# Inverted-bottleneck convolution followed by a four-direction selective scan over 8x8 windows

A Trainium2 kernel in raw Bass, and a series of changes to it. Each change is traced through the code, then its result is given.

The kernel works through image bands of 8 rows, and each `iteration` walks 48 scan slots, six channel tiles of eight state pairs each. In every slot the tensor engine broadcasts B and C into `psB` and `psC` and sums state products into `psY`, the scalar engine copies B out and makes `dA`, the GpSimd engine makes `dBu`, and the vector engine runs the scan and multiplies its states by C. After the setup, all other matmuls (the convolution block, projections, step sizes and norms) take turns in two side banks of PSUM, whose fills and reads are counted by `side_ready` and `side_read` against the totals from `SideBanks`. Cumulative semaphores with a few starting credits order the engines, and `last` drains the final chunk after the loop.

## The inputs

The reference program's inputs, by name, type and shape:

~~~text
x: float32 [32, 96, 56, 56]
L0_conv_w1: float32 [576, 96, 1, 1]
L0_conv_g1: float32 [576]
L0_conv_b1: float32 [576]
L0_conv_m1: float32 [576]
L0_conv_v1: float32 [576]
L0_conv_wd: float32 [576, 1, 3, 3]
L0_conv_g2: float32 [576]
L0_conv_b2: float32 [576]
L0_conv_m2: float32 [576]
L0_conv_v2: float32 [576]
L0_conv_w3: float32 [96, 576, 1, 1]
L0_conv_g3: float32 [96]
L0_conv_b3: float32 [96]
L0_conv_m3: float32 [96]
L0_conv_v3: float32 [96]
L1_conv_gamma: float32 [96]
L1_conv_beta: float32 [96]
L1_conv_alpha: float32 []
L1_conv_ln1_g: float32 [96]
L1_conv_ln1_b: float32 [96]
L1_conv_in_proj_w: float32 [96, 384]
L1_conv_conv_w: float32 [192, 1, 3, 3]
L1_conv_conv_b: float32 [192]
L1_conv_x_proj_w: float32 [4, 38, 192]
L1_conv_dt_w: float32 [4, 192, 6]
L1_conv_dt_b: float32 [4, 192]
L1_conv_A_logs: float32 [768, 16]
L1_conv_Ds: float32 [768]
L1_conv_outnorm_g: float32 [192]
L1_conv_outnorm_b: float32 [192]
L1_conv_out_proj_w: float32 [192, 96]
~~~

## The kernel

This version passes the check below. Parts that the changes do not touch are left out, as marked.

~~~python
import concourse.bass as bass
from concourse import mybir
from contextlib import ExitStack
import numpy as np
B, C, HW, WS = 32, 96, 56, 8
NWR = HW // WS
NP = WS * HW
WP = WS * WS
HALO = (WS + 2) * HW
HH = HALO // 2
CHUNKS = B * NWR
E6, MT = 6 * C, 5
DN, NS, K, DTR = 2 * C, 16, 4, C // 16
DB = DN - 128
TILES = 6
PAIRS = 8
SLOTS = TILES * PAIRS
XP = WS + 2
EPS = 1e-5
LN_SMALL = 2.0 ** -11
EXP_CAP = 2.0 ** 60
def rows_of(t):
    return min(128, E6 - 128 * t)
PACK = [("w1", E6), ("w3", MT * C), ("wd", MT * 9),
# ... lines 25 to 37 left out
PACKED = _at
SIDE = [("xp2", 1, 3), ("xp3", 1, 3), ("up0_0", 3, 4), ("up0_1", 4, 5), ("cenA", 5, 6), ("cenB", 5, 6),
# ... lines 40 to 47 left out
F_SIDE = ["cenA", "cenB", "varY", "outp"]
DT_SLOT = {int(name[2:]): slot for name, slot, _ in SIDE if name.startswith("dt")}
DT_TURN = {t: i for i, t in enumerate([3, 4, 5, 0, 1, 2])}
class SideBanks:
    def __init__(self, names, before):
        self.at = {x: (i % 2, i // 2) for i, x in enumerate(names)}
        self.per = [(len(names) + 1) // 2, len(names) // 2]
        self.before = before
    def bank(self, name):
        return self.at[name][0]
    def fills(self, name, n):
        bank, nth = self.at[name]
        return self.before[bank] + nth + 1 + self.per[bank] * n
    def after(self, n):
        return [self.before[i] + self.per[i] * n for i in range(2)]
def build(nc, x_dev, pack, mask, x1_dram, out):
    fp32, bf16 = mybir.dt.float32, mybir.dt.bfloat16
    ALU, ACT = mybir.AluOpType, mybir.ActivationFunctionType
    ctx = ExitStack()
    with ctx:
        def sb(name, shape, dt=fp32):
            return ctx.enter_context(nc.sbuf_tensor(name, shape, dt))
        def sem(name):
            return ctx.enter_context(nc.semaphore(name))
        W = sb("weights", [128, PACKED])
        def w(name, rows=128, a=0, n=None):
            at, width = COL[name]
            return W[0:rows, at + a:at + (width if n is None else a + n)]
# ... lines 76 to 79 left out
        Z = sb("zeroed_once", [128, sum(n for _, n in words)])
# ... lines 81 to 92 left out
        Q = z["Q"].bitcast(bf16).rearrange("p (k f) -> p k f", k=K)
# ... lines 94 to 104 left out
        A = sb("A", [128, TILES * NS])
# ... lines 106 to 139 left out
        psum = ctx.enter_context(nc.psum_tensor("psum", [128, 8, 512], fp32))
        psB, psC, psY, side = psum[:, 0:2, :], psum[:, 2:4, :], psum[:, 4:6, :], psum[:, 6:8, :]
        def win(ap):
            return ap.rearrange("p (w i j) -> p w i j", i=WS, j=WS)
        def turned(ap):
            return ap.rearrange("p (w i j) -> p w j i", i=WS, j=WS)
        def image_rows(ap):
            return ap.rearrange("p (i w j) -> p w i j", i=WS, j=WS)
        names = """packed zeroed_a zeroed_b folded_bn folded_ready ident_ready dsum inw_done seeded bn_ln bn_rs inb
            x_loaded mid_masked taps z2_made x1_made x1_stored stats_made aggregated rstd_ln rstd_made scale_made coef_made
            x1_loaded v_made eh_made e1h_made lh_made sgh_made h0_made lnx_made rs_made xn_made
            vz_made ez_made e1z_made lz_made sgz_made gate_made vu_made eu_made e1u_made lu_made sgu_made
            alphah_made resid_made u_made ut_made um_made
            f_made q_mid q_lo abs_made exp_made log_made poly0_made poly_made
            logsel_made logmax_made delta_made dtu_made
            b_bcast b_evac c_bcast da_made dbu_made scanned cmult reduced y_evac
            yas_made sy_made lny_made ry_made norm_made gated outs_made out_made out_stored rotated masks_in""".split()
        S = {x: sem(x) for x in names}
        side_ready = [sem("side_ready0"), sem("side_ready1")]
        side_read = [sem("side_read0"), sem("side_read1")]
        passed = {e: sem(f"passed_{i}") for i, e in enumerate((nc.tensor.engine, nc.vector.engine, nc.gpsimd.engine))}
        CREDIT = {"z2_made": 1, "scanned": 2, "dbu_made": 2, "cmult": 1, "delta_made": 2, "dtu_made": 2}
        sides_l0 = SideBanks(L0_SIDE, [0, 0])
        sides = SideBanks([x for x, _, _ in SIDE], sides_l0.after(NWR))
        sides_f = SideBanks(F_SIDE, sides.after(CHUNKS + 1))
        def wait_side(eng, ph, name, n):
            eng.wait_ge(side_ready[ph.bank(name)], ph.fills(name, n))
        def wait_read(eng, ph, name, n):
            eng.wait_ge(side_read[ph.bank(name)], ph.fills(name, n))
        def wait_apart(eng, semaphore, value):
            eng.wait_ge(semaphore, value)
            eng.sem_inc(passed[eng.engine], 1)
        def side_ps(ph, name, width=NP, rows=128):
            return side[0:rows, ph.bank(name), 0:width]
        def over_chunks(eng, l0_only, boundary, iteration, last):
# ... lines 175 to 186 left out
        def _(sp):
            sp.dma_start(W[:, :], pack).then_inc(S["packed"], 16)
            sp.dma_start(masks[:, :], mask).then_inc(S["masks_in"], 16)
            def load_x(m):
                sp.wait_ge(S["x1_made"], m)
                sp.dma_start(xin[:, :], x_dev[bass.ds(m, 1)].rearrange("a c f -> (a c) f")).then_inc(S["x_loaded"], 16)
            def store_x1(m):
                sp.wait_ge(S["x1_made"], m + 1)
                sp.dma_start(x1_dram[bass.ds(m, 1)].rearrange("a c f -> (a c) f"), x1o[:, :]).then_inc(S["x1_stored"], 16)
            def store_out(f):
                sp.wait_ge(S["out_made"], f + 1)
                sp.dma_start(out[bass.ds(f, 1)].rearrange("a c f -> (a c) f"), outb[:, :]).then_inc(S["out_stored"], 16)
            def l0_only(m, r):
                load_x(m)
                store_x1(m)
            def iteration(n, b, r):
                load_x(n + NWR)
                sp.wait_ge(S["x1_stored"], 16 * n + 16)
                sp.wait_ge(S["resid_made"], n)
                sp.dma_start(x1r[:, :], x1_dram[bass.ds(n, 1)].rearrange("a c f -> (a c) f")).then_inc(S["x1_loaded"], 16)
                store_out(n)
                sp.wait_ge(S["gated"], n + 1)
                sp.wait_ge(S["gate_made"], n)
                sp.dma_start(gateF[:, :, :], gateP[:, :, :]).then_inc(S["rotated"], 16)
                sp.dma_start(residF[0:C, :], residP[0:C, :]).then_inc(S["rotated"], 16)
                store_x1(n + NWR)
            def last(f):
                store_out(f)
            sp.wait_ge(S["packed"], 16)
            over_chunks(sp, l0_only, lambda b: None, iteration, last)
            sp.wait_ge(S["x1_stored"], 16 * (CHUNKS + 1 + NWR))
            sp.wait_ge(S["out_stored"], 16 * (CHUNKS + 2))
        @block.tensor
        def _(pe):
            mm = nc.tensor.matmul
            order = []
            def open_side(ph, name, n):
                pe.wait_ge(side_read[ph.bank(name)], ph.fills(name, n) - 1)
            def done_side(ph, name, ins):
                order.append(name)
                ins.then_inc(side_ready[ph.bank(name)], 1)
            def up(ph, m, n, t, half):
                if t == 0 and half == 0:
                    pe.wait_ge(S["x_loaded"], 16 * m + 16)
                name = f"up{t}_{half}"
                open_side(ph, name, n)
                done_side(ph, name, mm(side_ps(ph, name, HH, rows_of(t)), w("w1", C, 128 * t, rows_of(t)),
                                       xin[:, HH * half:HH * half + HH], start=True, stop=True))
            def down(ph, m, n):
                pe.wait_ge(S["z2_made"], 5 * m + 5 + CREDIT["z2_made"])
                open_side(ph, "down", n)
                for t in range(MT):
                    ins = mm(side_ps(ph, "down", NP, C), w("w3", rows_of(t), C * t, C), z2[0:rows_of(t), t, :],
                             start=t == 0, stop=t == MT - 1)
                done_side(ph, "down", ins)
            def project_x(n, k):
                name = f"xp{k}"
                if k == 0:
                    pe.wait_ge(S["u_made"], n + 1)
                if k == 1:
                    pe.wait_ge(S["ut_made"], n + 1)
                    pe.wait_ge(S["um_made"], n + 1)
                open_side(sides, name, n)
                lo, src = (0, uA) if k % 2 == 0 else (DB, uAT)
                mm(side_ps(sides, name), w("xpa", 128, 128 * k, 128), src, start=True, stop=False)
                at = COL["xpb"][0] + 128 * (k // 2)
                done_side(sides, name, mm(side_ps(sides, name), W[lo:lo + DB, at:at + 128], uM[lo:lo + DB, :],
                                          start=False, stop=True))
            def steps(n, t):
                name = f"dt{t}"
                if t in (0, 3):
                    pe.wait_ge(S["f_made"], 4 * n + (2 if t == 3 else 4))
                if t % 3 < 2:
                    open_side(sides, name, n)
                else:
                    wait_apart(pe, side_read[sides.bank(name)], sides.fills(name, n) - 1)
                k0 = 0 if t < 3 else 2
                if t % 3 < 2:
                    k = k0 + t % 3
                    ins = mm(side_ps(sides, name), w("dta", 64, 128 * k, 128), Fk[:, k % 2, :], start=True, stop=True)
                else:
                    ps = side[:, sides.bank(name), 0:NP]
                    mm(ps[0:DB], w("dtm", 64, DB * k0, DB), Fk[:, 0, :], start=True, stop=True)
                    ins = mm(ps[DB:128], w("dtm", 64, DB * (k0 + 1), DB), Fk[:, 1, :], start=True, stop=True)
                done_side(sides, name, ins)
            def one(ph, name, n, lhs, rhs, rows):
                open_side(ph, name, n)
                done_side(ph, name, mm(side_ps(ph, name, NP, rows), lhs, rhs, start=True, stop=True))
            def in_project(n, j):
                name = ("inA", "inB", "inZA", "inZB")[j]
                one(sides, name, n, w("inw", C, 128 * j, 128), sq[:, :], 128)
            def window_conv(n, name, diag, xp):
                open_side(sides, name, n)
                for tap in range(9):
                    di, dj = tap // 3, tap % 3
                    ins = mm(side_ps(sides, name), diag[:, tap, :], xp[:, :, di:di + WS, dj:dj + WS],
                             start=tap == 0, stop=tap == 8)
                done_side(sides, name, ins)
            def broadcast(p, first_row, ps, done):
                t, n0 = p // PAIRS, 2 * (p % PAIRS)
                k0 = 0 if t < 3 else 2
                for j in range(2):
                    row = first_row + n0 + j
                    if t % 3 < 2:
                        ins = mm(ps[:, j, 0:NP], sel[:, row, :], Q[:, k0 + t % 3, :], start=True, stop=True)
                    else:
                        mm(ps[0:DB, j, 0:NP], sel[:, row, 0:DB], Q[:, k0, :], start=True, stop=True)
                        ins = mm(ps[DB:128, j, 0:NP], sel[:, row, 0:DB], Q[:, k0 + 1, :], start=True, stop=True)
                ins.then_inc(done, 1)
            def scan_slot(n, p):
                s = SLOTS * n + p
                if p < SLOTS:
                    if p == 0:
                        pe.wait_ge(S["q_lo"], 4 * n)
                    if p == 24:
                        pe.wait_ge(S["q_lo"], 4 * n + 2)
                    pe.wait_ge(S["b_evac"], s)
                    broadcast(p, 0, psB, S["b_bcast"])
                c_and_sum(n, p)
            def c_and_sum(n, p):
                s = SLOTS * n + p
                pe.wait_ge(S["cmult"], s - 1 + CREDIT["cmult"])
                broadcast((p - 2) % SLOTS, NS, psC, S["c_bcast"])
                q = (p - 3) % SLOTS
                t = q // PAIRS
                if q % PAIRS == 0:
                    pe.wait_ge(S["y_evac"], 6 * n + t)
                for j in range(2):
                    ins = mm(psY[:, t % 2, 0:NP], w("ident"), hC[:, q % 2, NP * j:NP * j + NP],
                             start=q % PAIRS == 0 and j == 0, stop=q % PAIRS == PAIRS - 1 and j == 1)
                ins.then_inc(S["reduced"], 1)
            def center_y(ph, f, n, name, wa, wlo, whi, rows):
                if name == "cenA":
                    pe.wait_ge(S["yas_made"], f + 1)
                    pe.wait_ge(S["y_evac"], 6 * f + 1)
                open_side(ph, name, n)
                ps = side_ps(ph, name, NP, rows)
                mm(ps, wa, yAs, start=True, stop=False)
                mm(ps, wlo, ysM, start=False, stop=False)
                done_side(ph, name, mm(ps, whi, turned(ysM), start=False, stop=True))
            def var_y(ph, n):
                wait_read(pe, ph, "cenA", n)
                wait_read(pe, ph, "cenB", n)
                open_side(ph, "varY", n)
                mm(side_ps(ph, "varY"), w("one192"), sY[:, 0, :], start=True, stop=False)
                done_side(ph, "varY", mm(side_ps(ph, "varY"), w("one192", DB), sY[0:DB, 1, :], start=False, stop=True))
            def out_project(ph, f, n):
                pe.wait_ge(S["gated"], f + 1)
                open_side(ph, "outp", n)
                mm(side_ps(ph, "outp", NP, C), w("owa"), cY[:, 0, :], start=True, stop=False)
                done_side(ph, "outp", mm(side_ps(ph, "outp", NP, C), w("owb", DB), cY[0:DB, 1, :], start=False, stop=True))
            def finish(ph, f, n, p):
                if p == 5:
                    center_y(ph, f, n, "cenA", w("cenaa"), w("cenalo"), w("cenahi"), 128)
                    center_y(ph, f, n, "cenB", w("cenba"), w("cenblo"), w("cenbhi"), DB)
                if p == 7:
                    var_y(ph, n)
                if p == 12:
                    out_project(ph, f, n)
            def l0_only(m, r):
                for t in range(MT):
                    up(sides_l0, m, m, t, 0)
                    up(sides_l0, m, m, t, 1)
                down(sides_l0, m, m)
            def iteration(n, b, r):
                order.clear()
                m = n + NWR
                for p in range(SLOTS):
                    scan_slot(n, p)
                    if p == 1:
                        project_x(n, 2)
                        project_x(n, 3)
                    if p == 6:
                        steps(n, 3)
                    if p == 7:
                        pe.wait_ge(S["h0_made"], n + 1)
                        one(sides, "center", n, w("cen96", C), h0[:, :], C)
                    if p == 9:
                        steps(n, 4)
                        wait_read(pe, sides, "center", n)
                        one(sides, "var", n, w("one96", C), sq[:, :], C)
                    if p == 12:
                        steps(n, 5)
                    finish(sides, n, n, p)
                    if p == 13:
                        pe.wait_ge(S["xn_made"], n + 1)
                        in_project(n, 0)
                        in_project(n, 1)
                    if p == 14:
                        in_project(n, 2)
                        in_project(n, 3)
                    if p == 15:
                        wait_read(pe, sides, "inA", n)
                        window_conv(n, "convA", diagA, xpA)
                    if p == 17:
                        wait_read(pe, sides, "inB", n)
                        window_conv(n, "convB", diagB, xpB)
                    if p % 7 in (3, 4) and p < 35:
                        up(sides, m, n, p // 7, p % 7 - 3)
                    if p == 28:
                        project_x(n, 0)
                        project_x(n, 1)
                    if p == 31:
                        steps(n, 0)
                    if p == 34:
                        steps(n, 1)
                    if p == 37:
                        steps(n, 2)
                    if p == 44:
                        down(sides, m, n)
                assert order == [x for x, _, _ in SIDE]
            def last(f):
                c_and_sum(f, 0)
                c_and_sum(f, 1)
                c_and_sum(f, 2)
                for p in (5, 7, 12):
                    finish(sides_f, f, 0, p)
            pe.wait_ge(S["packed"], 16)
            for j in range(4):
                ins = mm(psY[:, 0, j:j + 1], w("inw", C, 128 * j, 128), w("lnb", C), start=True, stop=True)
            ins.then_inc(S["inw_done"], 1)
            pe.wait_ge(S["zeroed_a"], 1)
            pe.wait_ge(S["zeroed_b"], 1)
            mm(psY[:, 1, 0:NP], w("ident"), ysA, start=True, stop=False)
            pe.wait_ge(S["folded_ready"], 1)
            over_chunks(pe, l0_only, lambda b: None, iteration, last)
        @block.scalar
        def _(act):
            do = nc.scalar.activation
            def up_read(ph, m, n, t, half):
                name = f"up{t}_{half}"
                act.wait_ge(S["taps"], 9 * MT * m)
                wait_side(act, ph, name, n)
                R = rows_of(t)
                do(mid[0:R, t, 5 * half:5 * half + 5, 1:HW + 1],
                   side_ps(ph, name, HH, R).rearrange("p (r c) -> p r c", c=HW), ACT.Relu,
                   bias=o1[0:R, t:t + 1], scale=s1[0:R, t:t + 1]).then_inc(side_read[ph.bank(name)], 1)
            def depthwise_read(m, t):
                R = rows_of(t)
# ... lines 426 to 428 left out
            def down_read(ph, m, n):
                act.wait_ge(S["x1_made"], m)
                wait_side(act, ph, "down", n)
                do(y3[:, :], side_ps(ph, "down", NP, C), ACT.Identity, bias=o3[0:C, :],
                   scale=s3[0:C, :]).then_inc(side_read[ph.bank("down")], 1)
            def sigmoid_tail(buf, ready, ln_made, made, n):
                act.wait_ge(ready, n + 1)
                do(buf, buf, ACT.Ln).then_inc(ln_made, 1)
                act.wait_ge(ln_made, n + 1)
                do(buf, buf, ACT.Exp, scale=-1.0).then_inc(made, 1)
            def hi_parts(n, k):
                name = f"xp{k}"
                wait_side(act, sides, name, n)
                do(Q[:, k, :], side_ps(sides, name), ACT.Copy)
                do(Fk[:, k % 2, :], side_ps(sides, name, NP, 64), ACT.Copy).then_inc(S["f_made"], 1)
            def mid_part(n, k):
                wait_read(act, sides, f"xp{k}", n)
                do(Q[64:128, k, :], rest[64:128, k % 2, :], ACT.Copy).then_inc(S["q_mid"], 1)
            def step_abs(n, t):
                i, name = DT_TURN[t] % 2, f"dt{t}"
                act.wait_ge(S["delta_made"], 6 * n + DT_TURN[t] - 1 + CREDIT["delta_made"])
                wait_side(act, sides, name, n)
                do(dta_[:, i, :], side_ps(sides, name), ACT.Abs, bias=w("dtb", 128, t, 1)).then_inc(S["abs_made"], 1)
                do(dtm_[:, i, :], side_ps(sides, name), ACT.Relu, bias=w("dtb", 128, t, 1))\
                    .then_inc(side_read[sides.bank(name)], 1)
            def step_exp(n, t):
                i = DT_TURN[t] % 2
                act.wait_ge(S["abs_made"], 6 * n + DT_TURN[t] + 1)
                do(dte[:, i, :], dta_[:, i, :], ACT.Exp, scale=-1.0).then_inc(S["exp_made"], 1)
            def step_log(n, t):
                i = DT_TURN[t] % 2
                act.wait_ge(S["exp_made"], 6 * n + DT_TURN[t] + 1)
                do(dtl[:, i, :], dte[:, i, :], ACT.Ln, bias=1.0).then_inc(S["log_made"], 1)
            def scan_slot(n, p):
                s = SLOTS * n + p
                t, n0 = p // PAIRS, 2 * (p % PAIRS)
                act.wait_ge(S["b_bcast"], s + 1)
                act.wait_ge(S["dbu_made"], s + 1)
                do(Bsb[:, p % 2, :].rearrange("p (j f) -> p j f", j=2), psB[:, :, 0:NP], ACT.Copy)\
                    .then_inc(S["b_evac"], 1)
                if p % PAIRS == 0:
                    act.wait_ge(S["delta_made"], 6 * n + t)
                act.wait_ge(S["scanned"], s + 1)
                back = int(t >= 3)
                keep = slice(0, WP - 1) if back else slice(1, WP)
                src = delta[:, t, :].rearrange("p (w q) -> p w q", q=WP)[:, :, keep]
                for j in range(2):
                    dst = dA[:, p % 2, back + NP * j:back + NP * j + NP].rearrange("p (w q) -> p w q", q=WP)[:, :, keep]
                    ins = do(dst, src, ACT.Exp, scale=A[:, NS * t + n0 + j:NS * t + n0 + j + 1])
                ins.then_inc(S["da_made"], 1)
            def finish(ph, f, n, p):
                if p == 6:
                    for a, (name, R) in enumerate((("cenA", 128), ("cenB", DB))):
                        wait_side(act, ph, name, n)
                        do(cY[0:R, a, :], side_ps(ph, name, NP, R), ACT.Copy)
                        do(sY[0:R, a, :], side_ps(ph, name, NP, R), ACT.Square).then_inc(side_read[ph.bank(name)], 1)
                if p == 8:
                    wait_side(act, ph, "varY", n)
                    do(rY, side_ps(ph, "varY"), ACT.Ln, bias=sb_eps[:, 0:1]).then_inc(side_read[ph.bank("varY")], 1)
                    wait_read(act, ph, "varY", n)
                    do(rY, rY, ACT.Exp, scale=-0.5).then_inc(S["ry_made"], 1)
                if p == 13:
                    wait_side(act, ph, "outp", n)
                    act.wait_ge(S["out_made"], f)
                    do(outs[:, :], side_ps(ph, "outp", NP, C), ACT.Copy).then_inc(side_read[ph.bank("outp")], 1)
            def l0_only(m, r):
                for t in range(MT + 1):
# ... lines 496 to 506 left out
            def iteration(n, b, r):
                m = n + NWR
                for p in range(SLOTS):
                    scan_slot(n, p)
                    if p == 2:
# ... lines 512 to 525 left out
                    if p == 8:
                        wait_side(act, sides, "center", n)
                        do(cen[:, :], side_ps(sides, "center", NP, C), ACT.Copy)
                        do(sq[:, :], side_ps(sides, "center", NP, C), ACT.Square).then_inc(side_read[sides.bank("center")], 1)
                    if p == 10:
                        wait_side(act, sides, "var", n)
# ... lines 532 to 549 left out
                    for q, name, j, cb in ((16, "convA", 0, "cba"), (18, "convB", 1, "cbb")):
                        if p == q:
                            wait_side(act, sides, name, n)
                            do(vu[:, j, :], side_ps(sides, name), ACT.Identity, bias=w(cb))\
                                .then_inc(side_read[sides.bank(name)], 1)
                    if p == 18:
# ... lines 556 to 562 left out
                    if p == 28:
                        act.wait_ge(S["u_made"], n + 1)
                        do(turned(uM[DB:128]), win(vu[DB:128, 1, :]), ACT.Copy).then_inc(S["um_made"], 1)
                    if p == 29:
                        hi_parts(n, 0)
# ... lines 568 to 571 left out
                    for t, q in DT_SLOT.items():
# ... lines 573 to 576 left out
                        if p == q + 3:
                            step_log(n, t)
                    if p % 7 in (4, 5) and p < 36:
                        up_read(sides, m, n, p // 7, p % 7 - 4)
                    if p in (15, 22, 29, 36, 43):
# ... lines 582 to 584 left out
            def last(f):
                for p in (6, 8, 13):
                    finish(sides_f, f, 0, p)
# ... lines 588 to 590 left out
            act.wait_ge(S["zeroed_b"], 1)
            act.sem_inc(S["z2_made"], CREDIT["z2_made"])
            for i, (dst, src, R) in enumerate(((s1, "v1", 128), (s2, "v2", 128), (s3, "v3", C))):
                do(dst[0:R, :], w(src, R), ACT.Ln, bias=sb_eps[0:R, 0:1]).then_inc(S["bn_ln"], 1)
# ... lines 595 to 597 left out
            act.wait_ge(S["inw_done"], 1)
            do(inbias[:, :], psY[:, 0, 0:4], ACT.Copy).then_inc(S["inb"], 1)
            act.wait_ge(S["inb"], 1)
            act.wait_ge(S["folded_ready"], 1)
            over_chunks(act, l0_only, boundary, iteration, last)
        @block.vector
        def _(dve):
            V = nc.vector
            def tap(m, t, k):
                R = rows_of(t)
                done = 9 * MT * m + 9 * t + k
                src = mid[0:R, t, k // 3:k // 3 + WS, k % 3:k % 3 + HW]
                dst = acc[0:R, t % 2, :].rearrange("p (r c) -> p r c", c=HW)
                wk = w("wd", R, 9 * t + k, 1)
                if k == 0:
                    dve.wait_ge(S["mid_masked"], MT * m + t + 1)
                    dve.wait_ge(S["z2_made"], MT * m + t - 1 + CREDIT["z2_made"])
                    V.tensor_scalar(dst, src, wk, None, ALU.mult).then_inc(S["taps"], 1)
                else:
                    dve.wait_ge(S["taps"], done)
                    V.scalar_tensor_tensor(out=dst, in0=src, scalar=wk, in1=dst, op0=ALU.mult, op1=ALU.add)\
                        .then_inc(S["taps"], 1)
            def stat(m, r):
                dve.wait_ge(S["x1_made"], m + 1)
                V.bn_stats(stats[:, bass.ds(r * 6, 6)], x1o[:, :]).then_inc(S["stats_made"], 1)
            def cap_and_one(buf, ready, made, n):
                dve.wait_ge(ready, n + 1)
                V.tensor_scalar(buf, buf, EXP_CAP, 1.0, ALU.min, ALU.add).then_inc(made, 1)
            def rests(n, k):
                name = f"xp{k}"
                dve.wait_ge(S["f_made"], 4 * n + (k + 2) % 4 + 1)
                V.tensor_tensor(rest[64:128, k % 2, :], side[64:128, sides.bank(name), 0:NP], Q[64:128, k, :],
                                ALU.subtract).then_inc(side_read[sides.bank(name)], 1)
            def lo_part(n, k):
                dve.wait_ge(S["q_mid"], 4 * n + (k + 2) % 4 + 1)
                V.tensor_tensor(Q[96:128, k, :], rest[96:128, k % 2, :], Q[96:128, k, :], ALU.subtract)\
                    .then_inc(S["q_lo"], 1)
            def log_select(n, t):
                i, turn = DT_TURN[t] % 2, 6 * n + DT_TURN[t]
                dve.wait_ge(S["log_made"], turn + 1)
                V.scalar_tensor_tensor(out=dtl[:, i, :], in0=dte[:, i, :], scalar=LN_SMALL, in1=dtl[:, i, :],
                                       op0=ALU.is_ge, op1=ALU.mult).then_inc(S["logsel_made"], 1)
            def log_max(n, t):
                i, turn = DT_TURN[t] % 2, 6 * n + DT_TURN[t]
                dve.wait_ge(S["logsel_made"], turn + 1)
                dve.wait_ge(S["poly_made"], turn + 1)
                V.tensor_tensor(dtl[:, i, :], dtl[:, i, :], dtp[:, i, :], ALU.max).then_inc(S["logmax_made"], 1)
            def step_size(n, t):
# ... lines 646 to 648 left out
            def scan_slot(n, p):
                s = SLOTS * n + p
                back = int(p // PAIRS >= 3)
                dve.wait_ge(S["da_made"], s + 1)
                dve.wait_ge(S["dbu_made"], s + 1 + CREDIT["dbu_made"])
                dve.wait_ge(S["cmult"], s - 1 + CREDIT["cmult"])
                step = -1 if back else 1
                V.tensor_tensor_scan(h[:, p % 3, ::step], dA[:, p % 2, back:back + 2 * NP][:, ::step], dBu[:, p % 2, ::step],
                                     0.0, ALU.mult, ALU.add).then_inc(S["scanned"], 1)
                times_c(n, p)
            def times_c(n, p):
                s = SLOTS * n + p
                q = (p - 1) % SLOTS
                dve.wait_ge(S["c_bcast"], s + 2)
                dve.wait_ge(S["scanned"], s + CREDIT["scanned"])
                dve.wait_ge(S["reduced"], s + 1)
                V.tensor_tensor(hC[:, q % 2, :].rearrange("p (j f) -> p j f", j=2),
                                h[:, q % 3, :].rearrange("p (j f) -> p j f", j=2), psC[:, :, 0:NP],
                                ALU.mult).then_inc(S["cmult"], 1)
            def take_y(n, t, turn):
                p = (PAIRS * t + PAIRS + 2) % SLOTS
                dve.wait_ge(S["reduced"], SLOTS * n + p + 1)
                y = psY[:, t % 2, 0:NP]
                if t == 0:
                    ins = V.scalar_tensor_tensor(out=ysA, in0=uA, scalar=Dm[:, 0:1], in1=y, op0=ALU.mult, op1=ALU.add)
                elif t == 1:
                    ins = V.tensor_copy(ysAT, y)
                elif t == 2:
                    ins = V.scalar_tensor_tensor(out=ysM, in0=uM, scalar=Dm[:, 1:2], in1=y, op0=ALU.mult, op1=ALU.add)
                else:
                    ys = (ysA, ysAT, ysM)[t - 3]
                    ins = V.tensor_tensor(ys, ys, y, ALU.add)
                ins.then_inc(S["y_evac"], 1)
            def finish(f, p):
                parts = ((0, 128, "oga", "oba"), (1, DB, "ogb", "obb"))
                if p == 9:
                    dve.wait_ge(S["ry_made"], f + 1)
                    for a, R, g, _ in parts:
                        ins = V.scalar_tensor_tensor(out=cY[0:R, a, :], in0=cY[0:R, a, :], scalar=w(g, R),
                                                     in1=rY[0:R, :], op0=ALU.mult, op1=ALU.mult)
                    ins.then_inc(S["norm_made"], 1)
                if p == 10:
                    dve.wait_ge(S["norm_made"], f + 1)
                    dve.wait_ge(S["rotated"], 32 * f)
                    for a, R, _, o in parts:
                        ins = V.scalar_tensor_tensor(out=cY[0:R, a, :], in0=cY[0:R, a, :], scalar=w(o, R),
                                                     in1=gateF[0:R, a, :], op0=ALU.add, op1=ALU.mult)
                    ins.then_inc(S["gated"], 1)
# ... lines 697 to 708 left out
                dve.wait_ge(S["scale_made"], 2 * b + 2)
                V.tensor_tensor(coef[:, 3:4], w("beta", C), coef[:, 2:3], ALU.subtract).then_inc(S["coef_made"], 1)
            def iteration(n, b, r):
                m = n + NWR
                for p in range(SLOTS):
                    t, at = divmod(p - 6, 7)
                    if 0 <= t < MT and at < 2:
                        tap(m, t, 2 * at)
                    late_tap = (t, 2 * at + 1 if at < 2 else at + 2) if 0 <= t < MT else None
                    if p == 3:
                        rests(n, 2)
                        rests(n, 3)
                    if p == 30:
                        rests(n, 0)
                        rests(n, 1)
                    scan_slot(n, p)
                    if p == 2:
                        take_y(n, 5, 0)
                    if p % PAIRS == 2 and p > 2:
                        take_y(n, p // PAIRS - 1, p // PAIRS)
                    if p == 5:
                        lo_part(n, 2)
                        lo_part(n, 3)
                    if p == 4:
                        cap_and_one(sigh[:, :], S["eh_made"], S["e1h_made"], n)
                    finish(n, p)
                    if p == 17:
                        cap_and_one(sigz[:, :, :], S["ez_made"], S["e1z_made"], n)
                    if p == 20:
                        cap_and_one(sigu[:, :, :], S["eu_made"], S["e1u_made"], n)
                    if p == 27:
                        dve.wait_ge(S["sgu_made"], n + 1)
                        dve.wait_ge(S["y_evac"], 6 * n + 4)
                        V.tensor_tensor(uA, vu[:, 0, :], sigu[:, 0, :], ALU.mult)
                        V.tensor_tensor(uM[0:DB], vu[0:DB, 1, :], sigu[0:DB, 1, :], ALU.mult)
                        V.tensor_tensor(vu[DB:128, 1, :], vu[DB:128, 1, :], sigu[DB:128, 1, :], ALU.mult)\
                            .then_inc(S["u_made"], 1)
                    if p == 32:
                        lo_part(n, 0)
                        lo_part(n, 1)
                    for t, q in DT_SLOT.items():
                        if p == q + 4:
                            log_select(n, t)
                        if p == q + 5:
                            log_max(n, t)
                        if p == q + 6:
                            step_size(n, t)
                    if late_tap is not None:
                        tap(m, *late_tap)
                    if p == 47:
                        stat(m, r)
            def last(f):
                times_c(f, 0)
                take_y(f, 5, 0)
                finish(f, 9)
                finish(f, 10)
            V.memset(Z[:, 0:len_a], 0.0).then_inc(S["zeroed_a"], 1)
            dve.wait_ge(S["packed"], 16)
            dve.wait_ge(S["zeroed_b"], 1)
            dve.sem_inc(S["scanned"], CREDIT["scanned"])
            dve.sem_inc(S["cmult"], CREDIT["cmult"])
            dve.sem_inc(S["delta_made"], CREDIT["delta_made"])
            V.tensor_copy(sel[:, :, :], w("selcol").unsqueeze(2).to_broadcast([128, 32, 128]))
            for tapk in range(9):
                V.tensor_scalar(diagA[:, tapk, :], w("ident"), w("cwa", 128, tapk, 1), None, ALU.mult)
                V.tensor_scalar(diagB[:, tapk, :], w("ident"), w("cwb", 128, tapk, 1), None, ALU.mult)
# ... lines 775 to 796 left out
        def _(pool):
            G = nc.gpsimd
            def mask_rows(ph, m, n, r, t):
                for half in range(2):
                    name = f"up{t}_{half}"
                    wait_apart(pool, side_read[ph.bank(name)], ph.fills(name, n))
                R = rows_of(t)
# ... lines 804 to 814 left out
            def poly(n, t):
                i, turn = DT_TURN[t] % 2, 6 * n + DT_TURN[t] + 1
                wait_apart(pool, S["exp_made"], turn)
                G.tensor_scalar(dtp[:, i, :], dte[:, i, :], -0.5, 1.0, ALU.mult, ALU.add).then_inc(S["poly0_made"], 1)
                pool.wait_ge(S["poly0_made"], turn)
                G.tensor_tensor(dtp[:, i, :], dtp[:, i, :], dte[:, i, :], ALU.mult).then_inc(S["poly_made"], 1)
            def step_u(n, t):
                pool.wait_ge(S["delta_made"], 6 * n + DT_TURN[t] + 1 + CREDIT["delta_made"])
                G.tensor_tensor(dtu[:, t, :], delta[:, t, :], (uA, uAT, uM)[t % 3], ALU.mult).then_inc(S["dtu_made"], 1)
            def scan_slot(n, p):
                s = SLOTS * n + p
                t = p // PAIRS
                if p % PAIRS == 0:
                    pool.wait_ge(S["dtu_made"], 6 * n + t)
                pool.wait_ge(S["b_evac"], s + 1)
                pool.wait_ge(S["scanned"], s + 1)
                G.tensor_tensor(dBu[:, p % 2, :].rearrange("p (j f) -> p j f", j=2),
                                Bsb[:, p % 2, :].rearrange("p (j f) -> p j f", j=2),
                                dtu[:, t, :].unsqueeze(1).to_broadcast([128, 2, NP]), ALU.mult).then_inc(S["dbu_made"], 1)
            def finish(ph, f, n, p):
                if p == 3:
                    pool.wait_ge(S["y_evac"], 6 * f + 1)
                    G.tensor_tensor(win(yAs), win(ysA), turned(ysAT), ALU.add).then_inc(S["yas_made"], 1)
                if p == 14:
                    wait_read(pool, ph, "outp", n)
                    pool.wait_ge(S["rotated"], 32 * f)
                    pool.wait_ge(S["out_stored"], 16 * f)
                    G.tensor_tensor(outb[:, :], outs[:, :], residF[0:C, :], ALU.add).then_inc(S["out_made"], 1)
# ... lines 843 to 846 left out
            def iteration(n, b, r):
                m = n + NWR
                for p in range(SLOTS):
                    scan_slot(n, p)
                    finish(sides, n, n, p)
                    if p == 6:
                        pool.wait_ge(S["sgh_made"], n + 1)
                        G.tensor_tensor(h0[:, :], v[:, :], sigh[:, :], ALU.mult).then_inc(S["h0_made"], 1)
                    if p == 11:
                        pool.wait_ge(S["rs_made"], n + 1)
                        G.tensor_tensor(sq[:, :], cen[:, :], sq[:, :], ALU.mult).then_inc(S["xn_made"], 1)
                    if p == 21:
                        pool.wait_ge(S["sgz_made"], n + 1)
                        pool.wait_ge(S["rotated"], 32 * n + 32)
                        G.tensor_tensor(gateP[:, :, :], vz[:, :, :], sigz[:, :, :], ALU.mult).then_inc(S["gate_made"], 1)
                    if p == 22:
                        wait_apart(pool, S["h0_made"], n + 1)
                        G.tensor_scalar(v[:, :], h0[:, :], w("alpha", C), 0.0, ALU.mult, ALU.add).then_inc(S["alphah_made"], 1)
                        pool.wait_ge(S["alphah_made"], n + 1)
                        G.tensor_tensor(residP[0:C, :], v[:, :], x1r[:, :], ALU.add).then_inc(S["resid_made"], 1)
                    if p == 27:
                        pool.wait_ge(S["y_evac"], 6 * n + 4)
                        pool.wait_ge(S["sgu_made"], n + 1)
                        G.tensor_tensor(turned(uAT), win(vu[:, 0, :]), win(sigu[:, 0, :]), ALU.mult).then_inc(S["ut_made"], 1)
                    for t, q in DT_SLOT.items():
                        if p == q + 3:
                            poly(n, t)
                        if p == q + 7:
                            step_u(n, t)
                    if p % 7 == 5 and p < 35:
                        mask_rows(sides, m, n, r, p // 7)
                    if p == 46:
                        residual_l0(sides, m, n)
            def last(f):
                finish(sides_f, f, 0, 3)
                finish(sides_f, f, 0, 14)
# ... lines 883 to 890 left out
def kernel(**inputs):
# ... lines 892 to 905 left out
    def by_tile(a):
        a = a.reshape(E6, -1)
        a = np.concatenate([a, np.zeros((MT * 128 - E6, a.shape[1]), a.dtype)])
        return a.reshape(MT, 128, -1).transpose(1, 0, 2).reshape(128, -1)
# ... lines 910 to 945 left out
    def by_scan_tile(a):
        a = a.reshape(K, DN, -1)
        mixed = [np.concatenate([a[k, 128:], a[k + 1, 128:]]) for k in (0, 2)]
        return np.stack([a[0, :128], a[1, :128], mixed[0], a[2, :128], a[3, :128], mixed[1]], 1)
# ... lines 950 to 982 left out
    aps = {k: nc.dram_tensor(k, a.shape, fp32, kind="ExternalInput").ap() for k, a in ins.items()}
    x1_dram = nc.dram_tensor("x1_dram", (CHUNKS + 1 + NWR, C, NP), fp32).ap()
    out = nc.dram_tensor("out", (CHUNKS + 2, C, NP), fp32, kind="ExternalOutput").ap()
# ... lines 986 to 990 left out
~~~

## The check

Each version is built for the chip and then run in the instruction-level simulator with its race detector on. The run must end, and the outputs must be finite and agree with the reference within bounds. A version can fail by a data race (a PSUM bank conflict among them), a semaphore race, a deadlock, NaN or inf, wrong values, a read of memory that it has not written, or a refusal by the build. The simulator fills memory that was never written with NaN and refuses most reads of bytes that still belong to an earlier tile.

## Change 1, to the kernel above

~~~diff
--- before.py
+++ after.py
@@ -305,9 +305,9 @@
                 c_and_sum(n, p)
             def c_and_sum(n, p):
                 s = SLOTS * n + p
-                pe.wait_ge(S["cmult"], s - 1 + CREDIT["cmult"])
-                broadcast((p - 2) % SLOTS, NS, psC, S["c_bcast"])
-                q = (p - 3) % SLOTS
+                pe.wait_ge(S["cmult"], s + CREDIT["cmult"])
+                broadcast((p - 1) % SLOTS, NS, psC, S["c_bcast"])
+                q = (p - 2) % SLOTS
                 t = q // PAIRS
                 if q % PAIRS == 0:
                     pe.wait_ge(S["y_evac"], 6 * n + t)
~~~

In `c_and_sum`, the tensor engine broadcasts C for pair `p - 1`, sums `hC` for pair `p - 2`, and waits for one more count of `cmult`, while the vector engine's code stays as it was. Two things are to be checked: whether the `cmult` wait in `c_and_sum` and the `c_bcast` wait in `times_c` can both be met, and whether `psC` holds the pair that `times_c` multiplies.

`c_and_sum` in slot `s` waits for `cmult` at `s + CREDIT["cmult"]`, which is `s + 1`, and only then broadcasts and raises `c_bcast` to `s + 1`. The vector engine starts `cmult` at 1, and `times_c` in slot `s` raises it to `s + 2`. Before that, `times_c` waits for `c_bcast` at `s + 2`, the count that the tensor engine's slot `s + 1` supplies. That slot waits for `cmult` at `s + 2`, the count that this same `times_c` supplies.

The circle closes in the first slots. Slot 0 passes on the credit: `cmult` is 1, and `c_bcast` becomes 1. In slot 1 the tensor engine needs `cmult` 2 and stops ahead of its C broadcast. `times_c(0, 0)` needs `c_bcast` 2 and stops ahead of its multiply. Neither count can move.

`psC` carries a second fault. A count of `s + 2` now stands for pair `p`, while `times_c` multiplies `h` of pair `p - 1`. No `times_c` gets that far, so the deadlock is met first.

Verdict: it deadlocks.

Result: the version deadlocked.

~~~text
DeadlockException: Deadlock detected!
simulate(): machine quiescent with 17 timeline(s) still parked — deadlock:
  Core 0: PE waits for DVE, DVE waits for PE.
  The program has branches, so an instruction said to be still to come may never run.
  Core 0: PE is stuck at I-257 (Matmult, kernel.py:291): cmult (Sem168) is 1 and must be >= 2. DVE I-3186 (TensorTensor, kernel.py:665) would add 1, but comes 1 instruction after I-3185, where DVE is stuck; 96 more instructions would add to it.
  Core 0: DVE is stuck at I-3185 (EventSemaphore, just before kernel.py:665): c_bcast (Sem164) is 1 and must be >= 2. PE I-248 (Matmult, kernel.py:294) adds 1 on each pass of its loop, and PE is stuck in that loop at I-257; 98 more instructions would add to it.
[cut]
~~~

## Change 2, to the kernel above

This one passes the check and is taken as given; later changes start from it.

~~~diff
--- before.py
+++ after.py
@@ -150,7 +150,7 @@
             x1_loaded v_made eh_made e1h_made lh_made sgh_made h0_made lnx_made rs_made xn_made
             vz_made ez_made e1z_made lz_made sgz_made gate_made vu_made eu_made e1u_made lu_made sgu_made
             alphah_made resid_made u_made ut_made um_made
-            f_made q_mid q_lo abs_made exp_made log_made poly0_made poly_made
+            q_hi f_made q_mid q_lo abs_made exp_made log_made poly0_made poly_made
             logsel_made logmax_made delta_made dtu_made
             b_bcast b_evac c_bcast da_made dbu_made scanned cmult reduced y_evac
             yas_made sy_made lny_made ry_made norm_made gated outs_made out_made out_stored rotated masks_in""".split()
@@ -305,9 +305,9 @@
                 c_and_sum(n, p)
             def c_and_sum(n, p):
                 s = SLOTS * n + p
-                pe.wait_ge(S["cmult"], s - 1 + CREDIT["cmult"])
-                broadcast((p - 2) % SLOTS, NS, psC, S["c_bcast"])
-                q = (p - 3) % SLOTS
+                pe.wait_ge(S["cmult"], s + CREDIT["cmult"])
+                broadcast((p - 1) % SLOTS, NS, psC, S["c_bcast"])
+                q = (p - 2) % SLOTS
                 t = q // PAIRS
                 if q % PAIRS == 0:
                     pe.wait_ge(S["y_evac"], 6 * n + t)
@@ -398,7 +398,6 @@
             def last(f):
                 c_and_sum(f, 0)
                 c_and_sum(f, 1)
-                c_and_sum(f, 2)
                 for p in (5, 7, 12):
                     finish(sides_f, f, 0, p)
             pe.wait_ge(S["packed"], 16)
@@ -439,7 +438,7 @@
             def hi_parts(n, k):
                 name = f"xp{k}"
                 wait_side(act, sides, name, n)
-                do(Q[:, k, :], side_ps(sides, name), ACT.Copy)
+                do(Q[:, k, :], side_ps(sides, name), ACT.Copy).then_inc(S["q_hi"], 1)
                 do(Fk[:, k % 2, :], side_ps(sides, name, NP, 64), ACT.Copy).then_inc(S["f_made"], 1)
             def mid_part(n, k):
                 wait_read(act, sides, f"xp{k}", n)
@@ -625,7 +624,7 @@
                 V.tensor_scalar(buf, buf, EXP_CAP, 1.0, ALU.min, ALU.add).then_inc(made, 1)
             def rests(n, k):
                 name = f"xp{k}"
-                dve.wait_ge(S["f_made"], 4 * n + (k + 2) % 4 + 1)
+                dve.wait_ge(S["q_hi"], 4 * n + (k + 2) % 4 + 1)
                 V.tensor_tensor(rest[64:128, k % 2, :], side[64:128, sides.bank(name), 0:NP], Q[64:128, k, :],
                                 ALU.subtract).then_inc(side_read[sides.bank(name)], 1)
             def lo_part(n, k):
@@ -659,14 +658,14 @@
             def times_c(n, p):
                 s = SLOTS * n + p
                 q = (p - 1) % SLOTS
-                dve.wait_ge(S["c_bcast"], s + 2)
+                dve.wait_ge(S["c_bcast"], s + 1)
                 dve.wait_ge(S["scanned"], s + CREDIT["scanned"])
-                dve.wait_ge(S["reduced"], s + 1)
+                dve.wait_ge(S["reduced"], s)
                 V.tensor_tensor(hC[:, q % 2, :].rearrange("p (j f) -> p j f", j=2),
                                 h[:, q % 3, :].rearrange("p (j f) -> p j f", j=2), psC[:, :, 0:NP],
                                 ALU.mult).then_inc(S["cmult"], 1)
             def take_y(n, t, turn):
-                p = (PAIRS * t + PAIRS + 2) % SLOTS
+                p = (PAIRS * t + PAIRS + 1) % SLOTS
                 dve.wait_ge(S["reduced"], SLOTS * n + p + 1)
                 y = psY[:, t % 2, 0:NP]
                 if t == 0:
@@ -715,17 +714,14 @@
                     if 0 <= t < MT and at < 2:
                         tap(m, t, 2 * at)
                     late_tap = (t, 2 * at + 1 if at < 2 else at + 2) if 0 <= t < MT else None
-                    if p == 3:
-                        rests(n, 2)
-                        rests(n, 3)
-                    if p == 30:
-                        rests(n, 0)
-                        rests(n, 1)
                     scan_slot(n, p)
                     if p == 2:
                         take_y(n, 5, 0)
                     if p % PAIRS == 2 and p > 2:
                         take_y(n, p // PAIRS - 1, p // PAIRS)
+                    if p == 3:
+                        rests(n, 2)
+                        rests(n, 3)
                     if p == 5:
                         lo_part(n, 2)
                         lo_part(n, 3)
@@ -743,6 +739,9 @@
                         V.tensor_tensor(uM[0:DB], vu[0:DB, 1, :], sigu[0:DB, 1, :], ALU.mult)
                         V.tensor_tensor(vu[DB:128, 1, :], vu[DB:128, 1, :], sigu[DB:128, 1, :], ALU.mult)\
                             .then_inc(S["u_made"], 1)
+                    if p == 30:
+                        rests(n, 0)
+                        rests(n, 1)
                     if p == 32:
                         lo_part(n, 0)
                         lo_part(n, 1)
~~~

## Change 3, on top of change 2

~~~diff
--- before.py
+++ after.py
@@ -398,6 +398,7 @@
             def last(f):
                 c_and_sum(f, 0)
                 c_and_sum(f, 1)
+                c_and_sum(f, 2)
                 for p in (5, 7, 12):
                     finish(sides_f, f, 0, p)
             pe.wait_ge(S["packed"], 16)
~~~

The tensor engine's `last` again calls `c_and_sum(f, 2)` after the calls for slots 0 and 1. Two things are to be checked: whether the vector engine's `last` raises `cmult` to the count that this call waits for, and whether the call's matmuls into `psC` and `psY` leave intact what `times_c(f, 0)` and `take_y(f, 5, 0)` read.

`cmult` is raised by the starting credit of 1 and once by each `times_c`. The 48 slots of iterations 0 to `f - 1` bring it to `48f + 1`. The vector engine's `last` calls `times_c(f, 0)` once, which makes `48f + 2`. In the added call `s` is `48f + 2`, and `pe.wait_ge(S["cmult"], s + CREDIT["cmult"])` asks for `48f + 3`. No line supplies that count, so the tensor engine stops there.

The call's matmuls stand behind that wait, so none of them touches `psC` or `psY`. `take_y(f, 5, 0)` needs `reduced` at `48f + 2`, which `c_and_sum(f, 1)` has given, and it reads `psY[:, 1]` intact.

The stop still holds everything behind it. `finish` for 5, 7 and 12 comes after the call, so the `cenA` of `last` is never filled. The scalar engine waits for that fill in its `finish` at 6 and never raises `ry_made` to `f + 1`. The vector engine waits for `ry_made` at `f + 1` in `finish(f, 9)`, with no `times_c` left to issue. `out_made` stays short of `f + 1`, and the DMA of `store_out(f)` never starts.

Verdict: it deadlocks.

Result: the version deadlocked.

~~~text
DeadlockException: Deadlock detected!
simulate(): machine quiescent with 25 timeline(s) still parked — deadlock:
  core 0 I-143: parked on SemWait { wait: SyncWait { sync_type: semaphore, id: 179, ant_name: Some("out_made"), wait_mode: sem_ge_imm, wait_value: Some(226), wait_reg: None }, receive_overhead_ns: 0 }
  core 0 I-1595: parked on DeviceAcquire { device: Engine { engine: PE, component: WAIT_STAGE }, role: OTHER, parts: DeviceParts { mask: 65535, mode: 0 } }
  core 0 I-1595: parked on SemWait { wait: SyncWait { sync_type: semaphore, id: 169, ant_name: Some("cmult"), wait_mode: sem_ge_imm, wait_value: Some(10803), wait_reg: None }, receive_overhead_ns: 29 }
  core 0 I-1596: parked on DeviceAcquire { device: Engine { engine: PE, component: WAIT_STAGE }, role: OTHER, parts: DeviceParts { mask: 65535, mode: 0 } }
[cut]
~~~

## Change 4, on top of change 2

~~~diff
--- before.py
+++ after.py
@@ -624,7 +624,7 @@
                 V.tensor_scalar(buf, buf, EXP_CAP, 1.0, ALU.min, ALU.add).then_inc(made, 1)
             def rests(n, k):
                 name = f"xp{k}"
-                dve.wait_ge(S["q_hi"], 4 * n + (k + 2) % 4 + 1)
+                dve.wait_ge(S["f_made"], 4 * n + (k + 2) % 4 + 1)
                 V.tensor_tensor(rest[64:128, k % 2, :], side[64:128, sides.bank(name), 0:NP], Q[64:128, k, :],
                                 ALU.subtract).then_inc(side_read[sides.bank(name)], 1)
             def lo_part(n, k):
~~~

The wait in `rests` changes from `q_hi` to `f_made` at the same count, and `q_hi` is still incremented. Two things are to be checked: whether that count of `f_made` implies that `Q[64:128, k, :]` has been written, and whether the scalar engine can reach that increment in `hi_parts` without waiting on anything that follows `rests` on the vector engine.

`hi_parts` issues two copies on the scalar engine: first all 128 rows of `Q[:, k, :]`, which raises `q_hi`, then 64 rows into `Fk`, which raises `f_made`. Both read the same side bank, and both have `NP` = 448 elements per partition. Each call raises each semaphore once, so count `4 * n + (k + 2) % 4 + 1` names the same call on both. The Trainium skill's PSUM page calls ScalarE's queue strict FIFO, and its ScalarE page gives one pipelined element per cycle per lane. The `Fk` copy therefore ends behind the `Q` copy, and its count implies that `Q[64:128, k, :]` is written. It also shows that `Fk` has finished with the bank that `rests` then releases.

Between the two `do` lines of `hi_parts` stands no wait. Whatever lets the scalar engine reach the `q_hi` count, on which `rests` waits in the version it starts from, brings it to `f_made` one instruction later, with nothing further asked of the vector engine. `q_hi` keeps rising with no waiter, which blocks nobody.

Verdict: it passes the check.

Result: the version passed the check.
